# A change to a kernel

A Trainium2 kernel in raw Bass. Each change is traced through the code before it is run; then its result is given, and at the end why.

## The inputs

From the reference program:

~~~python
kernel_name = 'mk_macaron_d1_jaxref_r4_a535d3'
~~~

The reference program's inputs, by name, type and shape:

~~~text
L0_attn_x: float32 [1, 4096, 256]
L0_attn_WQ: float32 [16, 16, 256]
L0_attn_WK: float32 [16, 16, 256]
L0_attn_WV: float32 [16, 16, 256]
L0_attn_WO: float32 [16, 256, 16]
L0_ffn_W_exp: float32 [256, 1024]
L0_ffn_b_exp: float32 [1024]
L0_ffn_up_weights: float32 [10, 512, 2, 2]
L0_ffn_up_bias: float32 [1024]
L0_ffn_down_weights: float32 [10, 512, 2, 2]
L0_ffn_W_con: float32 [1024, 256]
L0_ffn_b_con: float32 [256]
L0_ffn_down_bias: float32 [256]
~~~

## The kernel

This version passes the check below. Parts that the changes do not touch are left out, as marked.

~~~python
import concourse.bass as bass
from concourse import mybir
from contextlib import ExitStack
f32 = mybir.dt.float32
bf16 = mybir.dt.bfloat16
ALU = mybir.AluOpType
ACT = mybir.ActivationFunctionType
AX = mybir.AxisListType
S, D, H, DH = 4096, 256, 16, 16
HID, STAGES = 1024, 10
P = 128
TILE = 512
NT = S // TILE
NB = S // P
BT = TILE // P
DK = D // P
HB = HID // P
INNER = 7
DV = DH + 1
PARTS = 3
GROUPS = 6
SC = GROUPS * DH
SM = SC + PARTS
EPS = 1e-5
CH = [(j, c) for j in range(NT - 1, -1, -1) for c in range(j, -1, -1)]
# ... lines 26 to 31 stand in the diff
Q32 = 32
def w_offset(s):
    return 32 * (2 ** s - 1)
W_LEN = w_offset(INNER)
INNER_DMAS = sum(min(HB, P // 2 ** (s + 1)) for s in range(INNER))
def program(nc, x, w_exp_t, up_w, up_b, down_w, w_con, b_con, down_b, wq, wk, wv, wo, out):
    ctx = ExitStack()
    with ctx:
        def sb(name, shape, dt=f32):
            return ctx.enter_context(nc.sbuf_tensor(name, shape, dt))
        def sem(name):
            return ctx.enter_context(nc.semaphore(name))
        X = sb("X", [P, NB, D])
        OA = sb("OA", [P, NB, D])
        V = sb("V", [P, NB, H, DV])
        QK = sb("QK", [P, 4 * S // 2])
        PG = sb("PG", [P, HB, TILE])
        PB = [[PG[:, 4 * i + 2 * k:4 * i + 2 * k + 2, :] for k in range(2)] for i in range(2)]
        SEL = sb("SEL", [P, Q32])
        VH = sb("VH", [P, NB, DV])
        MU = sb("MU", [P, DK, HID])
        MD = sb("MD", [P, HB, D])
        WQ, WK, WV, WO = (sb(n, [P, DK, D]) for n in ("WQ", "WK", "WV", "WO"))
        XN = sb("XN", [P, BT, D])
        XT = sb("XT", [P, DK, TILE])
# ... lines 57 to 62 stand in the diff
        ident = sb("ident", [P, P])
        identb = sb("identb", [P, P], bf16)
        beta = sb("beta", [P, INNER])
# ... lines 66 to 69 left out
        GB = sb("GB", [P, HB])
        OB = sb("OB", [P, D])
        OB2 = REST[0][:, 0:D]
        BNS = sb("BNS", [P, NB, 6])
        LN = sb("LN", [P, 4, NB])
        MEAN = sb("MEAN", [P, NB])
        RSTD = sb("RSTD", [P, NB])
        MXP = sb("MXP", [P, NB, NT])
        NEGM = sb("NEGM", [P, 3, NB // 2])
        MP = sb("MP", [P, 2, PARTS, NB // 2], bf16)
        MROW = [sb(f"MROW{i}", [PARTS * NB // 2, P], bf16) for i in range(2)]
        RC = sb("RC", [P, BT])
# ... lines 82 to 89 stand in the diff
        g_ = G[:, :, :].rearrange("p a b -> p (a b)")
        def fold_scratch(t):
            o = W_LEN
# ... lines 93 to 104 left out
        scratch = {n: nc.dram_tensor(f"{n}_parts", [PARTS, H * DH, S], bf16).ap() for n in "qk"}
# ... lines 106 to 109 left out
        a_up, a_down = sem("a_up"), sem("a_down")
        fold_ps, fold_ev, mix_a, mix_v, mu_ps, mu_ev = (
            sem(n) for n in ("fold_ps", "fold_ev", "mix_a", "mix_v", "mu_ps", "mu_ev"))
        at_ps, at_ev, md_ps, md_ev, gb_rdy, ob_rdy = (
# ... lines 114 to 119 stand in the diff
        parts_out = [sem(f"parts_out{i}") for i in range(2)]
        v_ps, v_ev = sem("v_ps"), sem("v_ev")
        att_init = sem("att_init")
        ld_cur = [sem(f"ld_cur{t}") for t in range(NT)]
        ld_nxt = [sem(f"ld_nxt{t}") for t in range(NT)]
# ... lines 125 to 128 left out
        pv_done = sem("pv_done")
        vh_rdy, mx_ps, mx_red, m_step, m_rdy, mt_ps, mt_ev = (
            sem(n) for n in ("vh_rdy", "mx_ps", "mx_red", "m_step", "m_rdy", "mt_ps", "mt_ev"))
        ot_ev, os_ps, os_ev, ot_ps = sem("ot_ev"), sem("os_ps"), sem("os_ev"), sem("ot_ps")
# ... lines 133 to 138 stand in the diff
            return bass.ds(t * BT, BT) if not isinstance(t, int) else slice(t * BT, (t + 1) * BT)
        def block_at(t, b):
            return bass.ds(t * BT + b, 1) if not isinstance(t, int) else slice(t * BT + b, t * BT + b + 1)
        def inner_product(eng, F, link):
            cur = F["a"][1]
            for s in range(INNER):
# ... lines 145 to 148 left out
                xa, xb = F["xa"][:, 0:HB * n], F["xb"][:, 0:HB * n]
# ... lines 150 to 187 left out
        def _(sp):
# ... lines 189 to 215 left out
                inner_weights(down_w, FD["w"], s, in_down)
            for i in range(2):
                sp.dma_start(WC[i].rearrange("p (b d) -> p b d", d=D),
# ... lines 219 to 232 stand in the diff
                def part(name, p0, n, rep):
                    s = scratch[name][p0:p0 + n, hs, ts]
                    return s.to_broadcast([rep, DH, TILE]) if rep > 1 else s
                for dst, name, r0, p0, n, rep in (
# ... lines 237 to 243 stand in the diff
                c0 = (1 - g) * (S // 2)
# ... lines 245 to 257 stand in the diff
                    sp.wait_ge(st_ps[1], h * NCH + LAST[j] + 1)
                    sp.sem_inc(passed[3], 1)
                    load_slice(CK, CQ, h + 1, j, ld_cur[j])
# ... lines 261 to 266 left out
                    if j == 3:
                        load_m(2 * h + 2, 0)
            with sp.Fori(0, H - 2) as h:
# ... lines 270 to 279 stand in the diff
        @block.gpsimd
        def _(pool):
            seq = [0]
# ... lines 283 to 300 left out
            pool.sem_inc(a_down, 1)
            pool.sem_inc(parts_done, FREE_REST)
            def add_bias(t, n):
                pool.wait_ge(xn_rdy, n + 1)
# ... lines 305 to 317 stand in the diff
                                            ALU.subtract).then_inc(parts_done, 1)
            def copy_v(h, j, done):
                pool.wait_ge(pv_done, done + FREE_PB)
                pool.sem_inc(passed[0], 1)
# ... lines 322 to 343 left out
            for j in range(NT - 1, 0, -1):
                nc.gpsimd.tensor_copy(VH[:, j * BT:(j + 1) * BT, :],
                                      V[:, j * BT:(j + 1) * BT, 0, :]).then_inc(vh_rdy, 1)
            with pool.Fori(0, H - 1) as h:
# ... lines 348 to 354 stand in the diff
            act.sem_inc(v_ev, FREE_V)
            for b in range(HB):
                act.wait_ge(fold_ps, b + 1)
                nc.scalar.activation(T0[:, b, :], bank(b, BW), ACT.Copy).then_inc(fold_ev, 1)
# ... lines 359 to 373 left out
            for i in range(2):
                act.wait_ge(at_ps, i + 1)
                nc.scalar.activation(AT[:, i * 512:(i + 1) * 512], bank(4 + i), ACT.Copy).then_inc(at_ev, 1)
            for i in range(4):
# ... lines 378 to 408 stand in the diff
                j, c = CH[n]
                act.wait_ge(pv_done, h * NCH + n + 1)
                for half in range(2):
# ... lines 412 to 428 left out
                        take_sums(h, j)
            with act.Fori(0, H - 1) as h:
# ... lines 431 to 444 stand in the diff
            def link(ins):
                seq[0] += 1
                ins.then_inc(dve_seq, 1)
                dve.wait_ge(dve_seq, seq[0])
# ... lines 449 to 457 left out
            for s in range(INNER):
                v = ident[:, :].rearrange("p (h b l) -> p h b l", b=2, l=2 ** s)[:, :, 1, :]
                last = nc.vector.tensor_reduce(beta[:, s:s + 1], v, AX.XY, ALU.add)
# ... lines 461 to 466 left out
            def stats(t, b):
                nc.vector.bn_stats(BNS[:, block_at(t, b), :].rearrange("p o s -> p (o s)"),
                                   X[:, block_at(t, b), :].rearrange("p o d -> p (o d)")).then_inc(bns_done, 1)
            for t in range(NT):
# ... lines 471 to 494 stand in the diff
                        dve.wait_ge(mix_v, HB * (k + 3 * down))
                    dve.wait_ge(mix_a, HB * 3 * down + i + 1)
                    nc.vector.scalar_tensor_tensor(mix_dst(down, k, b), mix_src(down, k, ib), wb,
                                                   TT[:, b, 0:D if down else BW], ALU.mult, ALU.add
# ... lines 499 to 503 left out
            nc.vector.tensor_tensor(GB[:, :], T1[:, :, D], UB[:, :], ALU.add).then_inc(gb_rdy, 1)
            dve.wait_ge(in_bias, 32)
            link(nc.vector.tensor_tensor(OB[:, :], OB[:, :], OB2[:, :], ALU.add))
            nc.vector.tensor_scalar(OB[:, :], OB[:, :], 0.5, None, ALU.mult).then_inc(ob_rdy, 1)
# ... lines 508 to 580 stand in the diff
                r = [NEGM[:, k, :] for k in range(3)]
                mp = [MP[:, grp, k, :] for k in range(PARTS)]
                def step(ins, k):
                    ins.then_inc(m_step, 1)
                    dve.wait_ge(m_step, i * 5 + k)
                dve.wait_ge(mx_red, g * NMX + (LAST[4] + 1) * BT * (1 - grp) + NMX * grp + FREE_MX)
                step(nc.vector.tensor_reduce(r[0], MXP[:, (1 - grp) * nb:(2 - grp) * nb, :], AX.X, ALU.max,
                                             negate=True), 1)
                step(nc.vector.tensor_copy(mp[0], r[0]), 2)
                step(nc.vector.tensor_tensor(r[1], r[0], mp[0], ALU.subtract), 3)
                step(nc.vector.tensor_copy(mp[1], r[1]), 4)
                step(nc.vector.tensor_tensor(r[2], r[1], mp[1], ALU.subtract), 5)
                nc.vector.tensor_copy(mp[2], r[2]).then_inc(m_rdy, 1)
            def take_rows(i, grp):
                dve.wait_ge(mt_ps, i + 1)
                nc.vector.tensor_copy(MROW[grp][:, :], PS[0:PARTS * NB // 2, 7 * 512 + 256:7 * 512 + 256 + P // 2].bitcast(bf16)
                                      ).then_inc(mt_ev, 1)
# ... lines 598 to 601 left out
            def take_o(h, j):
# ... lines 603 to 606 left out
                nc.vector.reciprocal(RC[:, :], O[:, :, DH]).then_inc(o_rc, 1)
                dve.wait_ge(o_rc, q + 1)
# ... lines 609 to 636 stand in the diff
                            take_rows(2 * h + 2, 0)
                    if s == TB_AT:
                        take_rows(2 * h + 1, 1)
                if more:
                    split_maxima(h + 1, 1)
# ... lines 642 to 654 stand in the diff
            pe.sem_inc(y_ps, 1)
            pe.sem_inc(pv_done, FREE_PB)
            pe.sem_inc(os_ps, 1)
# ... lines 658 to 664 left out
            for i in range(4):
                for k in range(4):
                    last = nc.tensor.transpose(PS[:, i * 512 + k * P:i * 512 + (k + 1) * P],
# ... lines 668 to 670 left out
            for i in range(2):
                for k in range(4):
                    b = 4 * i + k
                    last = nc.tensor.transpose(PS[:, (4 + i) * 512 + k * P:(4 + i) * 512 + (k + 1) * P],
# ... lines 675 to 678 left out
            for i in range(4):
                for k in range(2):
                    b = 2 * i + k
# ... lines 682 to 746 stand in the diff
            def scores(h, n, half):
                j, c = CH[n]
                if half == 0 and j == NT - 1:
                    pe.wait_ge(ld_cur[c], h * SLICE + SLICE)
# ... lines 751 to 784 left out
            def add_tiles(h, j, more):
# ... lines 786 to 792 left out
                for b in range(BT):
                    last = mm(PS[b * Q32:(b + 1) * Q32, 7 * 512:7 * 512 + P], SEL[:, :], OTS[:, b * P:(b + 1) * P],
                              start=True, stop=True, skip_group_check=True)
                last.then_inc(os_ps, 1)
            def turn_sums(h, j):
# ... lines 798 to 811 stand in the diff
                pe.wait_ge(m_rdy, i + 1)
                pe.sem_inc(passed[2], 1)
                nc.tensor.transpose(PS[0:PARTS * NB // 2, 7 * 512 + 256:7 * 512 + 256 + P // 2].bitcast(bf16),
                                    MP[:, grp, :, :].rearrange("p a b -> p (a b)"), identb[:, :]).then_inc(mt_ps, 1)
            def turn(h, more):
                for s in range(LAG, NCH + LAG):
                    hs, n = slot(h, s)
# ... lines 819 to 852 stand in the diff
            scores(0, 1, 1)
            values(0, 0, 0)
            values(0, 0, 1)
# ... lines 856 to 869 stand in the diff
    import concourse.bacc as bacc
    from concourse.bass_utils import run_bass_kernel_spmd
# ... lines 872 to 894 left out
~~~

## The check

Each version is built for the chip and then run in the instruction-level simulator with its race detector on. The run must end, and the outputs must be finite and agree with the reference within bounds. A version can fail by a data race, a semaphore race, a deadlock, NaN or inf, wrong values, a read of memory that it has not written, or a refusal by the build. The simulator fills memory that was never written with NaN and refuses most reads of bytes that still belong to an earlier tile.

## Change 1, to the kernel above

~~~diff
--- before.py
+++ after.py
@@ -26,6 +26,9 @@
 NCH = len(CH)
 LAST = {j: max(n for n, (a, _) in enumerate(CH) if a == j) for j in range(NT)}
 NMX = NCH * BT
+MX0 = [[(CH.index((j, c)), qs) for c in range(j, -1, -1) for qs in range(BT)] for j in range(NT)]
+MX0_START = [sum(len(m) for m in MX0[:j]) for j in range(NT)]
+MX0_FIRST = BT * BT
 SLICE = 6 * 16
 LAG = 2
 TB_AT, TA_AT = 4, 30
@@ -57,6 +60,7 @@
         G = PG
         SP3 = [sb(f"SP{i}", [P, PARTS, TILE], bf16) for i in range(2)]
         REST = [sb(f"REST{i}", [P, TILE]) for i in range(2)]
+        XN2A, XT2A = (OA[:, 4 * i:4 * i + 4, :] for i in range(2))
         OTS = XT[:, 0, :]
         OS = XN[:, 0, 0:P]
         MASK = sb("MASK", [P, TILE + 3 * P], bf16)
@@ -82,8 +86,13 @@
         PS = ctx.enter_context(nc.psum_tensor("PS", [P, 8 * 512], f32))
         def bank(b, n=512):
             return PS[:, b * 512:b * 512 + n]
+        def y_half(b):
+            return PS[:, 6 * 512 + (b % 2) * D:6 * 512 + (b % 2 + 1) * D]
         def qk(i):
             return QK[:, i * (S // 2):(i + 1) * (S // 2)].bitcast(bf16)
+        XN2B = QK[:, 0:BT * D].rearrange("p (b d) -> p b d", b=BT)
+        XT2B = QK[:, BT * D:2 * BT * D].rearrange("p (k t) -> p k t", k=DK)
+        XT2A = XT2A.rearrange("p a b -> p (a b)").rearrange("p (k t) -> p k t", k=DK)
         CK, CQ, NK, NQ = (qk(i) for i in range(4))
         oa = OA[:, :, :].rearrange("p a b -> p (a b)")
         vv = V[:, :, :, :].rearrange("p a b c -> p (a b c)")
@@ -114,6 +123,7 @@
             sem(n) for n in ("at_ps", "at_ev", "md_ps", "md_ev", "gb_rdy", "ob_rdy"))
         bns_done, ln_step, var_rdy, std_rdy = sem("bns_done"), sem("ln_step"), sem("var_rdy"), sem("std_rdy")
         xn_rdy, tr_ps, xt_rdy, xb_rdy = sem("xn_rdy"), sem("tr_ps"), sem("xt_rdy"), sem("xb_rdy")
+        or_rdy = sem("or_rdy")
         h_ps, gelu_done, y_ps, y_ev = sem("h_ps"), sem("gelu_done"), sem("y_ps"), sem("y_ev")
         qk_ps, hi_done, rest_done, mid_done, parts_done = (
             sem(n) for n in ("qk_ps", "hi_done", "rest_done", "mid_done", "parts_done"))
@@ -133,6 +143,23 @@
         o_rc, o_ev, out_done = sem("o_rc"), sem("o_ev"), sem("out_done")
         passed = [sem(f"passed_{e}") for e in ("pool", "dve", "pe", "sp")]
         FREE_Y, FREE_H, FREE_QK, FREE_REST, FREE_V, FREE_MX, FREE_O, FREE_PB = 2, 4, 4, 2, 2, 2, 1, 2
+        def seq_f(t):
+            return 2 * t - 1 if t else 0
+        def seq_p(t):
+            return 2 * t + 2 if t < NT - 1 else 2 * NT - 1
+        def seq_w(t):
+            return 2 * NT + 2 * t
+        def seq_f2(t):
+            return 2 * NT + 2 * t + 1
+        def y_w(t):
+            return NT + 2 * t - 1
+        def y_f2(t):
+            return NT + 2 * t + 2
+        Y_W0, Y_LAST = NT, 3 * NT - 1
+        def mx0_beside(t):
+            late = [(t - 2, i) for i in range(MX0_FIRST, len(MX0[t - 2]))] if t >= 2 else []
+            soon = [(t - 1, i) for i in range(min(MX0_FIRST, len(MX0[t - 1])))] if 1 <= t < NT else []
+            return late, soon
         x_v = x.rearrange("(t b p) d -> t p b d", p=P, b=BT)
         out_v = out.rearrange("(t b p) d -> t p b d", p=P, b=BT)
         def tile_blocks(t):
@@ -219,14 +246,6 @@
                              w_con[i * 512:(i + 1) * 512, :].rearrange("(b p) d -> p b d", p=P)).then_inc(in_wc, 16)
             for d, w in ((WQ, wq), (WK, wk), (WV, wv), (WO, wo)):
                 sp.dma_start(d[:, :, :], w.rearrange("(k p) n -> p k n", p=P)).then_inc(in_proj, 16)
-            with sp.Fori(0, NT) as t:
-                for w in range(4):
-                    sp.wait_ge(parts_done, t * 4 + w + 1 + FREE_REST)
-                    dst = scratch["q" if w < 2 else "k"][:, (w % 2) * P:(w % 2 + 1) * P, bass.ds(t * TILE, TILE)]
-                    sp.dma_start(dst.rearrange("a p t -> p a t"), SP3[w % 2][:, :, :]).then_inc(parts_out[w % 2], 16)
-            for i in range(2):
-                sp.wait_ge(parts_out[i], 16 * (2 * NT + 1))
-            sp.wait_ge(att_init, 2)
             def load_slice(kt, qt, h, j, sig):
                 ts = slice(j * TILE, (j + 1) * TILE)
                 hs = bass.ds(h * DH, DH) if not isinstance(h, int) else slice(h * DH, (h + 1) * DH)
@@ -237,7 +256,17 @@
                         (kt, "k", 0, 0, 3, 1), (kt, "k", 3, 0, 2, 1), (kt, "k", 5, 0, 1, 1),
                         (qt, "q", 0, 0, 1, 3), (qt, "q", 3, 1, 1, 2), (qt, "q", 5, 2, 1, 1)):
                     g = max(n, rep)
-                    sp.dma_start(dst[r0 * DH:(r0 + g) * DH, ts], part(name, p0, n, rep)).then_inc(sig, 16)
+                    if dst is not None:
+                        sp.dma_start(dst[r0 * DH:(r0 + g) * DH, ts], part(name, p0, n, rep)).then_inc(sig, 16)
+            for t in range(NT):
+                for w in range(4):
+                    sp.wait_ge(parts_done, t * 4 + w + 1 + FREE_REST)
+                    dst = scratch["q" if w < 2 else "k"][:, (w % 2) * P:(w % 2 + 1) * P, t * TILE:(t + 1) * TILE]
+                    sp.dma_start(dst.rearrange("a p t -> p a t"), SP3[w % 2][:, :, :]).then_inc(parts_out[w % 2], 16)
+                for i in range(2):
+                    sp.wait_ge(parts_out[i], 16 * (2 * t + 3))
+                load_slice(NK, NQ, 0, t, ld_nxt[t])
+                load_slice(CK, CQ, 0, t, ld_cur[t])
             def load_m(i, g):
                 sp.wait_ge(mt_ev, i + 1)
                 half = NB // 2
@@ -245,13 +274,13 @@
                 for p in range(PARTS):
                     sp.dma_start(CQ[SC + p:SC + p + 1, c0:c0 + S // 2], MROW[g][p * half:(p + 1) * half, :]
                                  ).then_inc(m_ld[g], 16)
-            for j in range(NT - 1, -1, -1):
-                load_slice(NK, NQ, 0, j, ld_nxt[j])
-            for j in range(NT - 1, -1, -1):
-                load_slice(CK, CQ, 0, j, ld_cur[j])
-            for j in range(NT - 1, -1, -1):
-                sp.wait_ge(mx_ps, BT * LAST[j] + BT)
-                load_slice(NK, NQ, 1, j, ld_nxt[j])
+            sp.wait_ge(mx_ps, MX0_START[NT - 1])
+            for j in range(NT - 1):
+                load_slice(None, NQ, 1, j, ld_nxt[j])
+            for c in range(NT - 1, -1, -1):
+                sp.wait_ge(mx_ps, MX0_START[NT - 1] + BT * (NT - c))
+                load_slice(NK, None, 1, c, ld_nxt[c])
+            load_slice(None, NQ, 1, NT - 1, ld_nxt[NT - 1])
             load_m(0, 0)
             def head_loads(h, more):
                 for j in range(NT - 1, -1, -1):
@@ -270,10 +299,13 @@
                 head_loads(h, True)
             head_loads(H - 2, False)
             load_m(2 * H - 1, 1)
-            with sp.Fori(0, NT) as t:
-                sp.wait_ge(y_ev, (t + 2 * NT) * BT + BT + FREE_Y)
+            with sp.Fori(0, NT - 1) as t:
+                sp.wait_ge(y_ev, y_f2(t) * BT + BT + FREE_Y)
                 sp.dma_start(out.rearrange("(b p) d -> p b d", p=P)[:, bass.ds(t * BT, BT), :],
                              X[:, bass.ds(t * BT, BT), :]).then_inc(out_done, 16)
+            sp.wait_ge(y_ev, 3 * NT * BT + FREE_Y)
+            sp.dma_start(out.rearrange("(b p) d -> p b d", p=P)[:, NB - BT:NB, :], X[:, NB - BT:NB, :]
+                         ).then_inc(out_done, 16)
             sp.wait_ge(out_done, 16 * NT)
             for g in range(2):
                 sp.wait_ge(m_ld[g], 48 * H)
@@ -305,13 +337,12 @@
                 nc.gpsimd.tensor_tensor(X[:, tile_blocks(t), :], X[:, tile_blocks(t), :],
                                         OB[:, :].unsqueeze(1).to_broadcast([P, BT, D]), ALU.add).then_inc(xb_rdy, 1)
             pool.wait_ge(ob_rdy, 1)
-            with pool.Fori(0, NT) as t:
-                add_bias(t, t)
-            with pool.Fori(0, NT) as t:
-                for w in range(4):
-                    u = t * 4 + w
+            for t in range(NT + 1):
+                if t < NT:
+                    add_bias(t, seq_f(t))
+                for u in range((t - 1) * 4, t * 4) if t else ():
+                    w = u % 4
                     pool.wait_ge(rest_done, u + 1 + FREE_QK)
-                    pool.sem_inc(passed[0], 1)
                     nc.gpsimd.tensor_copy(SP3[w % 2][:, 1, :], REST[w % 2][:, :]).then_inc(mid_done, 1)
                     pool.wait_ge(mid_done, u + 1)
                     nc.gpsimd.tensor_tensor(SP3[w % 2][:, 2, :], REST[w % 2][:, :], SP3[w % 2][:, 1, :],
@@ -348,7 +379,7 @@
                 head_masks(h, True)
             head_masks(H - 1, False)
             with pool.Fori(0, NT) as t:
-                add_bias(t, t + 3 * NT)
+                add_bias(t, t + 2 * NT)
         @block.scalar
         def _(act):
             act.sem_inc(gelu_done, FREE_H)
@@ -378,31 +409,35 @@
                 act.wait_ge(md_ps, i + 1)
                 nc.scalar.activation(MD[:, 2 * i:2 * i + 2, :].rearrange("p a b -> p (a b)"), bank(4 + i), ACT.Copy,
                                      scale=0.5).then_inc(md_ev, 1)
-            def std(k):
+            def std(k, cols):
                 act.wait_ge(var_rdy, k + 1)
-                nc.scalar.activation(LN[:, 3, :], LN[:, 2, :], ACT.Sqrt).then_inc(std_rdy, 1)
+                nc.scalar.activation(LN[:, 3, cols], LN[:, 2, cols], ACT.Sqrt).then_inc(std_rdy, 1)
             def gelus(n, y):
                 act.wait_ge(y_ps, y * BT + 1)
                 for b in range(HB):
                     act.wait_ge(h_ps, n * HB + b + 1)
                     nc.scalar.activation(G[:, b, :], bank(2 + b % 4), ACT.Gelu, bias=GB[:, b:b + 1]
                                          ).then_inc(gelu_done, 1)
-            std(0)
+            std(0, slice(0, NB))
             act.wait_ge(gb_rdy, 1)
             act.wait_ge(md_ev, 4)
-            with act.Fori(0, NT) as t:
-                gelus(t, t)
-            std(1)
-            with act.Fori(0, NT) as t:
+            def project(t):
                 for w in range(4):
                     act.wait_ge(parts_out[w % 2], (t * 2 + w // 2) * 16 + 16)
                     act.wait_ge(qk_ps, t * 4 + w + 1)
                     nc.scalar.activation(SP3[w % 2][:, 0, :], bank(2 + w), ACT.Copy).then_inc(hi_done, 1)
                 for b in range(BT):
                     act.wait_ge(v_ps, t * BT + b + 1)
-                    nc.scalar.activation(V[:, bass.ds(t * BT + b, 1), :, 0:DH].rearrange("p o h v -> p (o h) v"),
-                                         bank(6 + b % 2, D).rearrange("p (h v) -> p h v", v=DH), ACT.Copy
+                    nc.scalar.activation(V[:, t * BT + b, :, 0:DH],
+                                         y_half(b).rearrange("p (h v) -> p h v", v=DH), ACT.Copy
                                          ).then_inc(v_ev, 1)
+            for t in range(NT + 1):
+                if t:
+                    std(t, slice(0, BT))
+                if t < NT:
+                    gelus(t, t)
+                if t:
+                    project(t - 1)
             act.sem_inc(exp_done[0], 1)
             act.sem_inc(exp_done[1], 1)
             def exps(h, n):
@@ -431,14 +466,17 @@
                 turn(h, True)
             turn(H - 1, False)
             def o_rows(t):
-                act.wait_ge(tr_ps, t + 2 * NT)
-                nc.scalar.activation(XN[:, :, :], OA[:, tile_blocks(t), :], ACT.Copy).then_inc(xn_rdy, 1)
+                if not isinstance(t, int):
+                    act.wait_ge(tr_ps, seq_w(t - 1) + 1)
+                nc.scalar.activation(XN2B[:, :, :], OA[:, tile_blocks(t), :], ACT.Copy).then_inc(or_rdy, 1)
             act.wait_ge(o_ev, H * NT + FREE_O)
-            with act.Fori(0, NT) as t:
-                o_rows(t)
-            std(2)
-            with act.Fori(0, NT) as t:
-                gelus(t + NT, t + 2 * NT)
+            o_rows(0)
+            std(NT + 1, slice(0, BT))
+            with act.Fori(0, NT - 1) as t:
+                o_rows(t + 1)
+                gelus(t + NT, y_f2(t) - 1)
+                std(t + NT + 2, slice(0, BT))
+            gelus(2 * NT - 1, Y_LAST)
         @block.vector
         def _(dve):
             seq = [0]
@@ -471,24 +509,25 @@
                 dve.wait_ge(x_in[t], 16)
                 for b in range(BT):
                     stats(t, b)
-            def finish_stats(k):
+            def finish_stats(k, cols, w, done, before_std=()):
                 def step(ins, n):
                     ins.then_inc(ln_step, 1)
-                    dve.wait_ge(ln_step, 6 * k + n)
-                me, mo = BNS[:, :, 1], BNS[:, :, 4]
-                ve, vo = BNS[:, :, 2], BNS[:, :, 5]
-                dve.wait_ge(bns_done, NB * (k + 1))
-                nc.vector.tensor_tensor(LN[:, 0, :], me, mo, ALU.add)
-                step(nc.vector.tensor_tensor(LN[:, 1, :], me, mo, ALU.subtract), 1)
-                nc.vector.tensor_scalar(MEAN[:, :], LN[:, 0, :], 0.5, None, ALU.mult)
-                step(nc.vector.tensor_tensor(LN[:, 2, :], LN[:, 1, :], LN[:, 1, :], ALU.mult), 2)
-                step(nc.vector.tensor_tensor(LN[:, 0, :], ve, vo, ALU.add), 3)
-                step(nc.vector.tensor_scalar(LN[:, 1, :], LN[:, 0, :], 1.0 / D, EPS, ALU.mult, ALU.add), 4)
-                nc.vector.scalar_tensor_tensor(LN[:, 2, :], LN[:, 2, :], 0.25, LN[:, 1, :], ALU.mult, ALU.add
-                                               ).then_inc(var_rdy, 1)
+                    dve.wait_ge(ln_step, 5 * k + n)
+                L = [LN[:, i, 0:w] for i in range(4)]
+                me, mo = BNS[:, cols, 1], BNS[:, cols, 4]
+                ve, vo = BNS[:, cols, 2], BNS[:, cols, 5]
+                dve.wait_ge(bns_done, done)
+                nc.vector.tensor_tensor(L[0], me, mo, ALU.add)
+                step(nc.vector.tensor_tensor(L[1], me, mo, ALU.subtract), 1)
+                nc.vector.tensor_scalar(MEAN[:, cols], L[0], 0.5, None, ALU.mult)
+                step(nc.vector.tensor_tensor(L[2], L[1], L[1], ALU.mult), 2)
+                step(nc.vector.tensor_tensor(L[0], ve, vo, ALU.add), 3)
+                step(nc.vector.tensor_scalar(L[1], L[0], 1.0 / D, EPS, ALU.mult, ALU.add), 4)
+                nc.vector.scalar_tensor_tensor(L[2], L[2], 0.25, L[1], ALU.mult, ALU.add).then_inc(var_rdy, 1)
+                for item in before_std:
+                    maximum0(*item)
                 dve.wait_ge(std_rdy, k + 1)
-                step(nc.vector.reciprocal(RSTD[:, :], LN[:, 3, :]), 5)
-                step(nc.vector.tensor_copy(LN[:, 0, :], RSTD[:, :]), 6)
+                step(nc.vector.reciprocal(RSTD[:, cols], L[3]), 5)
             def mix_v_side(down):
                 for i, (k, b, ia, ib, wa, wb) in enumerate(mix_steps(down)):
                     if b == 0 and (k or down):
@@ -508,73 +547,90 @@
             dve.wait_ge(mu_ps, 4)
             dve.wait_ge(gb_rdy, 1)
             mix_v_side(1)
-            finish_stats(0)
-            def normalize(t, n):
-                if not (isinstance(n, int) and n == 0):
-                    dve.wait_ge(tr_ps, n)
+            finish_stats(0, slice(0, NB), NB, NB)
+            def normalize(dst, t, before):
+                if before is not None:
+                    dve.wait_ge(tr_ps, before)
                 for b in range(BT):
                     last = nc.vector.tensor_scalar(
-                        XN[:, b, :], X[:, block_at(t, b), :].rearrange("p o d -> p (o d)"),
+                        dst[:, b, :], X[:, block_at(t, b), :].rearrange("p o d -> p (o d)"),
                         MEAN[:, block_at(t, b)], RSTD[:, block_at(t, b)], ALU.subtract, ALU.mult)
                 last.then_inc(xn_rdy, 1)
-            def take_transposed(n):
-                dve.wait_ge(tr_ps, n + 1)
+            def take_transposed(dst, seq):
+                dve.wait_ge(tr_ps, seq + 1)
                 for k in range(DK):
-                    last = nc.vector.tensor_copy(XT[:, k, :], bank(k))
+                    last = nc.vector.tensor_copy(dst[:, k, :], bank(k))
                 last.then_inc(xt_rdy, 1)
-            def residual(t, y, bias, with_stats):
-                if bias is not None:
-                    dve.wait_ge(xb_rdy, bias + 1)
+            def residual_block(t, y, b, beside=()):
+                for item in beside:
+                    maximum0(*item)
+                dve.wait_ge(y_ps, y * BT + b + 2)
+                xb = X[:, block_at(t, b), :].rearrange("p o d -> p (o d)")
+                nc.vector.tensor_tensor(xb, y_half(b), xb, ALU.add).then_inc(y_ev, 1)
+            def residual_stats(t, y):
                 for b in range(BT):
-                    dve.wait_ge(y_ps, y * BT + b + 2)
-                    xb = X[:, block_at(t, b), :].rearrange("p o d -> p (o d)")
-                    nc.vector.tensor_tensor(xb, bank(6 + b % 2, D), xb, ALU.add).then_inc(y_ev, 1)
-                if with_stats:
-                    for b in range(BT):
-                        dve.wait_ge(y_ev, y * BT + b + 1 + FREE_Y)
-                        stats(t, b)
-            def ffn(n0, y0, bias0, with_stats):
-                normalize(0, n0)
-                take_transposed(n0)
-                with dve.Fori(0, NT - 1) as t:
-                    normalize(t + 1, t + n0 + 1)
-                    take_transposed(t + n0 + 1)
-                    residual(t, t + y0, t + bias0, with_stats)
-                residual(NT - 1, NT - 1 + y0, NT - 1 + bias0, with_stats)
-            ffn(0, 0, 0, True)
-            nc.vector.memset(V[:, :, :, DH:DV], 1.0)
-            dve.wait_ge(xn_rdy, NT)
-            finish_stats(1)
-            def rests(t):
+                    dve.wait_ge(y_ev, y * BT + b + 1 + FREE_Y)
+                    stats(t, b)
+            def rests(t, beside=()):
                 for w in range(4):
+                    for item in beside[3 * w:3 * w + 3]:
+                        maximum0(*item)
                     u = t * 4 + w
                     dve.wait_ge(hi_done, u + 1)
                     dve.wait_ge(parts_done, u + 1)
                     nc.vector.tensor_tensor(REST[w % 2][:, :], bank(2 + w), SP3[w % 2][:, 0, :], ALU.subtract
                                             ).then_inc(rest_done, 1)
-            normalize(0, NT)
-            take_transposed(NT)
-            with dve.Fori(0, NT - 1) as t:
-                rests(t)
-                normalize(t + 1, t + NT + 1)
-                take_transposed(t + NT + 1)
-            rests(NT - 1)
-            nc.vector.memset(CK[96:SM, :], 1.0).then_inc(att_init, 1)
-            dve.wait_ge(v_ev, NT * BT + FREE_V)
-            nc.vector.memset(bank(6), 0.0).then_inc(att_init, 1)
-            def maximum(g, n, qs):
+            def maximum0(j, i):
+                n, qs = MX0[j][i]
+                maximum(MX0_START[j] + i, n, qs, 7)
+            def maximum(seq, n, qs, b):
                 j, c = CH[n]
-                dve.wait_ge(mx_ps, g * NMX + n * BT + qs + 1)
+                dve.wait_ge(mx_ps, seq + 1)
                 dst = MXP[:, BT * j + qs, c:c + 1]
                 if j == c:
                     w = (qs + 1) * P
-                    s = bank(4 + qs % 2, w)
+                    s = bank(b, w)
                     dve.sem_inc(passed[1], 1)
                     nc.vector.tensor_tensor_reduce(out=s, in0=s, in1=MASK[:, 3 * P - qs * P:3 * P - qs * P + w],
                                                    scale=1.0, scalar=-3e38, op0=ALU.add, op1=ALU.max,
                                                    accum_out=dst).then_inc(mx_red, 1)
                 else:
-                    nc.vector.tensor_reduce(dst, bank(4 + qs % 2), AX.X, ALU.max).then_inc(mx_red, 1)
+                    nc.vector.tensor_reduce(dst, bank(b), AX.X, ALU.max).then_inc(mx_red, 1)
+            dve.wait_ge(at_ps, 2)
+            nc.vector.memset(V[:, :, :, DH:DV], 1.0)
+            normalize(XN, 0, None)
+            take_transposed(XT, seq_f(0))
+            for t in range(NT + 1):
+                late, soon = mx0_beside(t)
+                if t:
+                    finish_stats(t, slice((t - 1) * BT, t * BT), BT, NB + t * BT, late[0:2] if t < NT else ())
+                    normalize(XN2A, t - 1, seq_p(t - 2) + 1 if t > 1 else None)
+                if t < NT:
+                    for item in late[2:3]:
+                        maximum0(*item)
+                if t + 1 < NT:
+                    normalize(XN, t + 1, seq_f(t) + 1)
+                if t < NT:
+                    for item in late[3:6]:
+                        maximum0(*item)
+                if t:
+                    take_transposed(XT2A, seq_p(t - 1))
+                    if t < NT:
+                        for item in late[6:]:
+                            maximum0(*item)
+                    rests(t - 1, late if t == NT else ())
+                if t + 1 < NT:
+                    take_transposed(XT, seq_f(t + 1))
+                if t < NT:
+                    dve.wait_ge(xb_rdy, t + 1)
+                    for b in range(BT):
+                        residual_block(t, t, b, soon[BT * b:BT * b + BT])
+                    residual_stats(t, t)
+            nc.vector.memset(CK[96:SM, :], 1.0).then_inc(att_init, 1)
+            for i, (n, qs) in enumerate(MX0[NT - 1]):
+                maximum(MX0_START[NT - 1] + i, n, qs, 4 + qs % 2)
+            dve.wait_ge(v_ev, NT * BT + FREE_V)
+            nc.vector.memset(bank(6), 0.0).then_inc(att_init, 1)
             def split_maxima(g, grp):
                 i = 2 * g + grp
                 nb = NB // 2
@@ -609,28 +665,25 @@
                 hs = slice(h * DH, (h + 1) * DH) if isinstance(h, int) else bass.ds(h * DH, DH)
                 nc.vector.tensor_tensor(OA[:, j * BT:(j + 1) * BT, hs], O[:, :, 0:DH],
                                         RC[:, :].unsqueeze(2).to_broadcast([P, BT, DH]), ALU.mult).then_inc(o_ev, 1)
-            for n in range(NCH):
-                for qs in range(BT):
-                    maximum(0, n, qs)
-                if n == LAST[4]:
-                    split_maxima(0, 0)
-                if n == TA_AT - LAG:
-                    take_rows(0, 0)
+            split_maxima(0, 0)
+            take_rows(0, 0)
             split_maxima(0, 1)
+            def head_maximum(g, n, qs):
+                maximum(g * NMX + n * BT + qs, n, qs, 4 + qs % 2)
             def turn(h, more):
                 for s in range(LAG, NCH + LAG):
                     done = chain(h, s)
                     if more:
-                        maximum(h + 1, s - LAG, 0)
+                        head_maximum(h + 1, s - LAG, 0)
                     for d in done:
                         take_added(*d)
                     if more:
-                        maximum(h + 1, s - LAG, 1)
+                        head_maximum(h + 1, s - LAG, 1)
                     for d in done:
                         take_o(*d)
                     if more:
-                        maximum(h + 1, s - LAG, 2)
-                        maximum(h + 1, s - LAG, 3)
+                        head_maximum(h + 1, s - LAG, 2)
+                        head_maximum(h + 1, s - LAG, 3)
                         if s - LAG == LAST[4]:
                             split_maxima(h + 1, 0)
                         if s == TA_AT:
@@ -642,13 +695,27 @@
             with dve.Fori(0, H - 1) as h:
                 turn(h, True)
             turn(H - 1, False)
-            take_transposed(2 * NT)
+            def projected(t, y):
+                for b in range(BT):
+                    residual_block(t, y, b)
+                residual_stats(t, y)
+                finish_stats(t + NT + 1, tile_blocks(t), BT, 2 * NB + t * BT + BT)
+            take_transposed(XT2B, seq_w(0))
+            projected(0, Y_W0)
+            normalize(XN, 0, None)
+            take_transposed(XT, seq_f2(0))
             with dve.Fori(0, NT - 1) as t:
-                residual(t, t + NT, None, True)
-                take_transposed(t + 2 * NT + 1)
-            residual(NT - 1, 2 * NT - 1, None, True)
-            finish_stats(2)
-            ffn(3 * NT, 2 * NT, NT, False)
+                take_transposed(XT2B, seq_w(t + 1))
+                projected(t + 1, y_w(t + 1))
+                normalize(XN, t + 1, seq_f2(t) + 1)
+                dve.wait_ge(xb_rdy, t + NT + 1)
+                for b in range(BT - 1):
+                    residual_block(t, y_f2(t), b)
+                take_transposed(XT, seq_f2(t + 1))
+                residual_block(t, y_f2(t), BT - 1)
+            dve.wait_ge(xb_rdy, 2 * NT)
+            for b in range(BT):
+                residual_block(NT - 1, Y_LAST, b)
         @block.tensor
         def _(pe):
             mm = nc.tensor.matmul
@@ -682,65 +749,98 @@
                     last = mm(PS[:, (4 + i) * 512 + k * D:(4 + i) * 512 + (k + 1) * D], AT[:, b * P:(b + 1) * P],
                               T1[:, b, 0:D], start=True, stop=True)
                 last.then_inc(md_ps, 1)
-            def transposes(n):
-                pe.wait_ge(xn_rdy, n + 1)
-                if not (isinstance(n, int) and n == 0):
-                    pe.wait_ge(xt_rdy, n)
+            def transposes(src, src_rdy, n, seq):
+                pe.wait_ge(src_rdy, n + 1)
+                if not (isinstance(seq, int) and seq == 0):
+                    pe.wait_ge(xt_rdy, seq)
                 for k in range(DK):
                     for b in range(BT):
                         last = nc.tensor.transpose(PS[:, k * 512 + b * P:k * 512 + (b + 1) * P],
-                                                   XN[:, b, k * P:(k + 1) * P], ident[:, :])
+                                                   src[:, b, k * P:(k + 1) * P], ident[:, :])
                 last.then_inc(tr_ps, 1)
-            def up(n, x):
-                pe.wait_ge(xt_rdy, x + 1)
-                for b in range(HB):
-                    pe.wait_ge(gelu_done, n * HB + b + 1)
-                    for k in range(DK):
-                        last = mm(bank(2 + b % 4), MU[:, k, b * P:(b + 1) * P], XT[:, k, :],
-                                  start=(k == 0), stop=(k == DK - 1))
-                    last.then_inc(h_ps, 1)
-            def y_out(y, lhs, rhs, nk):
-                for b in range(BT):
-                    pe.wait_ge(y_ev, y * BT + b + 1)
-                    for k in range(nk):
-                        last = mm(bank(6 + b % 2, D), lhs[:, k, b * P:(b + 1) * P], rhs[:, k, :],
-                                  start=(k == 0), stop=(k == nk - 1))
-                    last.then_inc(y_ps, 1)
-            def down(n, y):
-                pe.wait_ge(gelu_done, n * HB + HB + FREE_H)
-                y_out(y, G, MD, HB)
-            def ffn(n0, x0, y0):
-                transposes(x0)
-                with pe.Fori(0, NT - 1) as t:
-                    up(t + n0, t + x0)
-                    transposes(t + x0 + 1)
-                    down(t + n0, t + y0)
-                up(NT - 1 + n0, NT - 1 + x0)
-                down(NT - 1 + n0, NT - 1 + y0)
+            def up_block(b):
+                for k in range(DK):
+                    last = mm(bank(2 + b % 4), MU[:, k, b * P:(b + 1) * P], XT[:, k, :],
+                              start=(k == 0), stop=(k == DK - 1))
+                last.then_inc(h_ps, 1)
+            def y_block(b, lhs, rhs, nk, beside=()):
+                for k in range(nk):
+                    last = mm(y_half(b), lhs[:, k, b * P:(b + 1) * P], rhs[:, k, :],
+                              start=(k == 0), stop=(k == nk - 1))
+                    if k % 2:
+                        for item in beside[k // 2:k // 2 + 1]:
+                            maximum0(*item)
+                last.then_inc(y_ps, 1)
+            def maximum0(j, i):
+                seq = MX0_START[j] + i
+                if i == 0:
+                    pe.wait_ge(ld_nxt[j], SLICE)
+                pe.wait_ge(mx_red, seq + FREE_MX)
+                maximum(seq, *MX0[j][i], 7)
+            def maximum(seq, n, qs, b):
+                j, c = CH[n]
+                w = (qs + 1) * P if j == c else TILE
+                mm(bank(b, w), NQ[0:SC, (BT * j + qs) * P:(BT * j + qs + 1) * P],
+                   NK[0:SC, c * TILE:c * TILE + w], start=True, stop=True).then_inc(mx_ps, 1)
             pe.wait_ge(mu_ev, 4)
             pe.wait_ge(md_ev, 4)
-            ffn(0, 0, 0)
             pe.wait_ge(in_proj, 64)
-            def project(t):
-                pe.wait_ge(xt_rdy, t + NT + 1)
-                for w in range(4):
-                    pe.wait_ge(rest_done, t * 4 + w + 1)
-                    for k in range(DK):
-                        last = mm(bank(2 + w), (WQ if w < 2 else WK)[:, k, (w % 2) * P:(w % 2 + 1) * P], XT[:, k, :],
-                                  start=(k == 0), stop=(k == DK - 1))
-                    last.then_inc(qk_ps, 1)
-                for b in range(BT):
-                    pe.wait_ge(v_ev, t * BT + b + 1)
-                    for k in range(DK):
-                        last = mm(bank(6 + b % 2, D), XT[:, k, b * P:(b + 1) * P], WV[:, k, :],
-                                  start=(k == 0), stop=(k == DK - 1))
-                    last.then_inc(v_ps, 1)
-            transposes(NT)
-            with pe.Fori(0, NT - 1) as t:
-                project(t)
-                transposes(t + NT + 1)
-            project(NT - 1)
+            transposes(XN, xn_rdy, seq_f(0), seq_f(0))
+            for t in range(NT + 1):
+                late, soon = mx0_beside(t)
+                if t < NT:
+                    pe.wait_ge(xt_rdy, seq_f(t) + 1)
+                    for b in range(HB):
+                        if t and b == 6:
+                            transposes(XN2A, xn_rdy, seq_p(t - 1), seq_p(t - 1))
+                        if b < 4 and t >= 2:
+                            pe.wait_ge(rest_done, (t - 2) * 4 + b + 1 + FREE_QK)
+                        else:
+                            pe.wait_ge(gelu_done, t * HB + b + 1)
+                        up_block(b)
+                        for item in late[b:b + 1]:
+                            maximum0(*item)
+                else:
+                    transposes(XN2A, xn_rdy, seq_p(t - 1), seq_p(t - 1))
+                if t:
+                    pe.wait_ge(xt_rdy, seq_p(t - 1) + 1)
+                    for w in range(4):
+                        if t < NT:
+                            pe.wait_ge(gelu_done, t * HB + w + HB + 1)
+                        else:
+                            pe.wait_ge(rest_done, (t - 2) * 4 + w + 1 + FREE_QK)
+                        for k in range(DK):
+                            last = mm(bank(2 + w), (WQ if w < 2 else WK)[:, k, (w % 2) * P:(w % 2 + 1) * P],
+                                      XT2A[:, k, :], start=(k == 0), stop=(k == DK - 1))
+                        last.then_inc(qk_ps, 1)
+                        if t == NT:
+                            for item in late[3 * w:3 * w + 3]:
+                                maximum0(*item)
+                if t + 1 < NT:
+                    transposes(XN, xn_rdy, seq_f(t + 1), seq_f(t + 1))
+                if t:
+                    for b in range(BT):
+                        if b < 2:
+                            pe.wait_ge(y_ev, (t - 1) * BT + b + 2 + 1 + FREE_Y)
+                        else:
+                            pe.wait_ge(v_ev, (t - 1) * BT + b + 1)
+                        for k in range(DK):
+                            last = mm(y_half(b), XT2A[:, k, b * P:(b + 1) * P], WV[:, k, :],
+                                      start=(k == 0), stop=(k == DK - 1))
+                        last.then_inc(v_ps, 1)
+                if t < NT:
+                    pe.wait_ge(gelu_done, t * HB + HB + FREE_H)
+                    for b in range(BT):
+                        if b < 2 and t:
+                            pe.wait_ge(v_ev, (t - 1) * BT + b + 3 + FREE_V)
+                        else:
+                            pe.wait_ge(y_ev, t * BT + b + 1)
+                        y_block(b, G, MD, HB, soon[BT * b:BT * b + BT])
             pe.wait_ge(rest_done, 4 * NT + FREE_QK)
+            pe.wait_ge(ld_nxt[NT - 1], SLICE)
+            for i, (n, qs) in enumerate(MX0[NT - 1]):
+                pe.wait_ge(mx_red, MX0_START[NT - 1] + i + 1)
+                maximum(MX0_START[NT - 1] + i, n, qs, 4 + qs % 2)
             pe.wait_ge(v_ev, NT * BT + FREE_V)
             pe.wait_ge(att_init, 2)
             pe.wait_ge(const_rdy, 3)
@@ -798,14 +898,12 @@
                 q = h * NT + (NT - 1 - j)
                 pe.wait_ge(os_ev, q + 2)
                 nc.tensor.transpose(PS[:, 7 * 512 + P:7 * 512 + 2 * P], OS[:, :], ident[:, :]).then_inc(ot_ps, 1)
-            def maximum(g, n, qs):
+            def head_maximum(g, n, qs):
                 j, c = CH[n]
                 if qs == 0 and j == NT - 1:
                     pe.wait_ge(ld_nxt[c], g * SLICE + SLICE)
-                w = (qs + 1) * P if j == c else TILE
                 pe.wait_ge(mx_red, g * NMX + n * BT + qs + 1)
-                mm(bank(4 + qs % 2, w), NQ[0:SC, (BT * j + qs) * P:(BT * j + qs + 1) * P],
-                   NK[0:SC, c * TILE:c * TILE + w], start=True, stop=True).then_inc(mx_ps, 1)
+                maximum(g * NMX + n * BT + qs, n, qs, 4 + qs % 2)
             def rows(i, grp, evacuated):
                 if evacuated is not None:
                     pe.wait_ge(o_ev, evacuated)
@@ -819,34 +917,30 @@
                     ahead = s < NCH or more
                     done = chain(h, s)
                     if more:
-                        maximum(h + 1, s - LAG, 0)
+                        head_maximum(h + 1, s - LAG, 0)
                     if ahead:
                         scores(hs, n, 0)
                     for d in done:
                         add_tiles(*d, more)
                     if more:
-                        maximum(h + 1, s - LAG, 1)
+                        head_maximum(h + 1, s - LAG, 1)
                     if ahead:
                         scores(hs, n, 1)
                     for d in done:
                         turn_sums(*d)
                     if more:
-                        maximum(h + 1, s - LAG, 2)
+                        head_maximum(h + 1, s - LAG, 2)
                     if s <= NCH or more:
                         values(*slot(h, s - 1), 0)
                     if more:
-                        maximum(h + 1, s - LAG, 3)
+                        head_maximum(h + 1, s - LAG, 3)
                     if s <= NCH or more:
                         values(*slot(h, s - 1), 1)
                     if more and s == TA_AT:
                         rows(2 * h + 2, 0, h * NT + 4 + FREE_O)
                     if s == TB_AT:
                         rows(2 * h + 1, 1, h * NT + FREE_O)
-            for n in range(NCH):
-                for qs in range(BT):
-                    maximum(0, n, qs)
-                if n == TA_AT - LAG:
-                    rows(0, 0, None)
+            rows(0, 0, None)
             scores(0, 0, 0)
             scores(0, 0, 1)
             scores(0, 1, 0)
@@ -856,14 +950,32 @@
             with pe.Fori(0, H - 1) as h:
                 turn(h, True)
             turn(H - 1, False)
-            transposes(2 * NT)
+            def y_blocks(y, blocks, lhs, rhs, nk):
+                for b in blocks:
+                    pe.wait_ge(y_ev, y * BT + b + 1)
+                    y_block(b, lhs, rhs, nk)
+            def up2(t, ahead):
+                pe.wait_ge(xt_rdy, seq_f2(t) + 1)
+                for b in range(HB):
+                    if b == 6 and ahead:
+                        transposes(XN2B, or_rdy, t + 1, seq_w(t + 1))
+                    pe.wait_ge(gelu_done, (t + NT) * HB + b + 1)
+                    up_block(b)
+            transposes(XN2B, or_rdy, 0, seq_w(0))
+            pe.wait_ge(xt_rdy, seq_w(0) + 1)
+            y_blocks(Y_W0, range(BT), XT2B, WO, DK)
+            transposes(XN, xn_rdy, 2 * NT, seq_f2(0))
             with pe.Fori(0, NT - 1) as t:
-                pe.wait_ge(xt_rdy, t + 2 * NT + 1)
-                y_out(t + NT, XT, WO, DK)
-                transposes(t + 2 * NT + 1)
-            pe.wait_ge(xt_rdy, 3 * NT)
-            y_out(2 * NT - 1, XT, WO, DK)
-            ffn(NT, 3 * NT, 2 * NT)
+                up2(t, True)
+                pe.wait_ge(xt_rdy, seq_w(t + 1) + 1)
+                y_blocks(y_w(t + 1), range(BT), XT2B, WO, DK)
+                pe.wait_ge(gelu_done, (t + NT) * HB + HB + FREE_H)
+                y_blocks(y_f2(t), range(BT - 1), G, MD, HB)
+                transposes(XN, xn_rdy, t + 2 * NT + 1, seq_f2(t + 1))
+                y_blocks(y_f2(t), range(BT - 1, BT), G, MD, HB)
+            up2(NT - 1, False)
+            pe.wait_ge(gelu_done, 2 * NT * HB + FREE_H)
+            y_blocks(Y_LAST, range(BT), G, MD, HB)
 def kernel(L0_attn_x, L0_attn_WQ, L0_attn_WK, L0_attn_WV, L0_attn_WO, L0_ffn_W_exp, L0_ffn_b_exp,
            L0_ffn_up_weights, L0_ffn_up_bias, L0_ffn_down_weights, L0_ffn_W_con, L0_ffn_b_con, L0_ffn_down_bias):
     import numpy as np
~~~

### Trace

1. The hunks, in order.
- MX0 tables: head-0 maxima ordered by tile; `MX0_FIRST` = 16.
- `XN2A`, `XT2A` alias OA blocks 0-3 and 4-7.
- `y_half(b)`: both halves in bank 6; `XN2B`, `XT2B` alias QK columns 0-2047.
- New semaphore `or_rdy`; index helpers `seq_*`, `y_*`, `mx0_beside`.
- SP: parts stores and head-0 loads per tile; `att_init` wait removed; head-1 loads regated on `mx_ps`; output stores re-indexed.
- Pool: `add_bias` interleaved with the splits; final `add_bias(t, t + 2 * NT)`.
- ACT: `std` per tile, `project` after `gelus`, `o_rows` into XN2B.
- DVE: per-tile stats, `residual_block` on `y_half`, `maximum0` in bank 7, V memset moved, fused tail.
- PE: FFN, projection and maxima interleaved; fused WO/FFN2.

2. The bank mapping. Before, y and v blocks used `bank(6 + b % 2, D)`, so alternate blocks sat in banks 6 and 7. Now `y_half(0)` is columns 3072-3327 and `y_half(1)` is 3328-3583. Bank 6 spans 3072-3583, so both halves lie in it, over all 128 partitions. Do the waits keep PE out of bank 6 while another engine reads the other half?

3. Semaphore bases. `pe.sem_inc(y_ps, 1)` starts `y_ps` at 1. `FREE_Y` = 2 and the wait `y_ev, y * BT + b + 1 + FREE_Y` in `residual_stats` put `y_ev` at 2 to start; the line that pre-increments it is left out. `act.sem_inc(v_ev, FREE_V)` starts `v_ev` at 2.

4. First trip, t = 0, the down projection. `soon` is empty because t < 1.
- PE b=0: `pe.wait_ge(y_ev, t * BT + b + 1)` needs 1, met. Eight matmuls write half 0; `y_ps` becomes 2.
- DVE b=0: `dve.wait_ge(xb_rdy, 1)`, then `y_ps >= 2`, then `tensor_tensor(xb, y_half(0), xb, ALU.add)` reads bank 6; `y_ev` becomes 3.
- PE b=1: needs `y_ev >= 2`, met by the initial credit alone. Eight matmuls write half 1 of bank 6.
- DVE's read of half 0 waits only for block 0; PE's write of half 1 waits for nothing from DVE. No line orders the two in either direction.
- PE b=2 needs `y_ev >= 3`, the read of block 0; the read of block 1 (`y_ps >= 3`) is free to run beside this write into half 0.
The Trainium skill's "PSUM — Partial Sum Buffer" states that a TensorE write and a VectorE or ScalarE access to one bank and quadrant collide even at disjoint columns, and that guards must go by bank. This is an unordered PE write against a DVE read in bank 6.

5. Same question for the values, t = 1. PE b=0 waits `y_ev >= 0+0+2+1+2 = 5`, meaning three reads done (blocks 0-2). The DVE read of block 3 in half 1 brings `y_ev` to 6, so it may still run while PE writes half 0. PE b=1 waits `y_ev >= 6`, nothing on `v_ev`, while ACT reads `y_half(0)` after `v_ps >= 1`. Then the t = 1 down block b=0 waits `v_ev >= 0+0+3+2 = 5`, three copies done, leaving ACT's read of half 1 open. The waits protect addresses and never the bank; t = 4, t = 7 and every `y_blocks` call of the tail repeat the pattern.

6. Do the accumulation bits break values? Each block's group opens with `start=(k == 0)` and closes before the next block's first matmul. The interleaved `maximum0` matmuls go to bank 7, a different bank. A later `start` clears bits and not data, so the finished half keeps its sum and no wrong value follows from this.

7. Can anything stop the run before step 4? PE: `transposes(XN, xn_rdy, 0, 0)` waits `xn_rdy >= 1`, given by `normalize(XN, 0, None)`. DVE `take_transposed(XT, 0)` waits `tr_ps >= 1` and gives `xt_rdy` = 1. The up blocks at t = 0 wait `gelu_done >= b + 1` from a credit of 4; ACT `gelus(0, 0)` waits `y_ps >= 1`, met. `normalize(XN, 1, 1)` gives `xn_rdy` = 2, which `transposes(..., seq_f(1) = 1, 1)` needs. `gelu_done >= 12` arrives after eight Gelus. Pool `add_bias(0, 0)` waits `xn_rdy >= 1` and gives `xb_rdy` = 1. The path to the bank-6 accesses is open.

8. The moved V memset. `vv` is a flat view of V, possibly fold scratch; its uses are left out. `dve.wait_ge(at_ps, 2)` precedes the memset, and the readers it must follow cannot be traced from the printed lines.

9. `finish_stats` counts. Five `step` calls now match `5 * k + n`. Does `normalize` see a fresh RSTD? Step 5 waits for the reciprocal before it. `bns_done` needs 32 + 4t, supplied by `residual_stats(t - 1)`. `std(t, slice(0, BT))` reads the columns that `L[2]` writes with w = 4.

10. Order of `xn_rdy`. DVE issues XN0 (1), XN1 (2), then at t = 1 XN2A of tile 0 (3) and XN2 (4). `seq_p(0) + 1` = 3 and `seq_f(2) + 1` = 4 agree. At the end `seq_f(7)` = 13, `seq_p(6)` = 14, `seq_p(7)` = 15, total 16. The tail's `add_bias(t, t + 16)` waits 17 + t, which `normalize(XN, t)` supplies.

11. Bank 7 maxima. PE waits `mx_red >= seq + FREE_MX`, meaning all earlier reductions done, so the single bank is serialized. The first item of `MX0[7]` waits `mx_red >= 113` with 112 items before it and credit 2, and writes bank 4, apart from bank 7. These close.

12. Removed `sp.wait_ge(att_init, 2)`. SP's slice loads write rows 0-95 of CK; the memset writes `CK[96:SM]`, disjoint partitions. QK is not printed under another use before the loads; the fold scratch lines are left out.

13. SP and parts. `parts_out[i] >= 16 * (2t + 3)` covers both stores of tile t with the credit of 16 before `load_slice` reads scratch. Pool's removed `sem_inc(passed[0], 1)` sat between a wait and a copy; the Trainium skill does not say what it served, and its effect would come at t = 1, after step 4.

14. Tail aliases. `o_rows` writes XN2B over CK after `o_ev >= H * NT + FREE_O`, the last attention output, and later trips wait `tr_ps >= seq_w(t - 1) + 1`. `y_w(1)` = 9 and `y_f2(0)` = 10 follow `Y_W0` = 8. `y_f2(6)` = 22 precedes `Y_LAST` = 23. The counts fit.

15. Weighing. The bank-6 conflict of step 4 is missing its ordering on every schedule, appears on the first tile, and is reached without a block (step 7). It recurs in step 5. The V memset and the removed `passed[0]` increment are only possible faults on unseen lines. The riskiest new access is the PE write to `y_half(1)` under `y_ev >= 2`, and no printed line closes it. The forecast is a PSUM bank conflict reported as a data race.

Verdict before the run: it fails with a data race (chance of passing: 30 in 100).

### Result

The version failed with a data race.

~~~text
PsumBankConflict: PSUM bank conflict (core 0): DVE READ(PS) and the earlier PE WRITE(PS) both use PSUM bank 6, partitions 0-31, and nothing orders them: the earlier instruction is PE instruction #88 and engine DVE is only synchronized with PE instructions through #80.
Prior Instruction I-4746 :  PE Matmult out=[dt.float32@PS_set+3328:[[4096, 128], [1, 256]]] in=[dt.float32@MD_set+1792:[[2048, 128], [1, 256]], dt.float32@PG_set+3712:[[4096, 128], [1, 128]]] start_tensor_calc=False stop_tensor_calc=True tile_size=(128, 128) tile_position=(0, 0)  update:S[y_ps]++1
Current Instruction I-2652 : DVE TensorTensor wait:S[y_ps]>=2 out=[dt.float32@X_set:[[8192, 128], [1, 256]]] in=[dt.float32@PS_set+3072:[[4096, 128], [1, 256]], dt.float32@X_set:[[8192, 128], [1, 256]]] op=AluOpType.add  update:S[y_ev]++1
~~~

## Trying a fix

Steps 4 and 5 of the trace found this. The PE write at PS+3328 is half 1 from instruction #88; the DVE read at PS+3072, held by y_ps>=2, is half 0, both bank 6. Each write must wait for the preceding block's reader, tail included.

~~~diff
--- before.py
+++ after.py
@@ -821,8 +821,8 @@
                 if t:
                     for b in range(BT):
-                        if b < 2:
-                            pe.wait_ge(y_ev, (t - 1) * BT + b + 2 + 1 + FREE_Y)
+                        if b == 0:
+                            pe.wait_ge(y_ev, t * BT + FREE_Y)
                         else:
-                            pe.wait_ge(v_ev, (t - 1) * BT + b + 1)
+                            pe.wait_ge(v_ev, (t - 1) * BT + b + FREE_V)
                         for k in range(DK):
                             last = mm(y_half(b), XT2A[:, k, b * P:(b + 1) * P], WV[:, k, :],
@@ -832,8 +832,8 @@
                     pe.wait_ge(gelu_done, t * HB + HB + FREE_H)
                     for b in range(BT):
-                        if b < 2 and t:
-                            pe.wait_ge(v_ev, (t - 1) * BT + b + 3 + FREE_V)
+                        if b == 0 and t:
+                            pe.wait_ge(v_ev, t * BT + FREE_V)
                         else:
-                            pe.wait_ge(y_ev, t * BT + b + 1)
+                            pe.wait_ge(y_ev, t * BT + b + FREE_Y)
                         y_block(b, G, MD, HB, soon[BT * b:BT * b + BT])
             pe.wait_ge(rest_done, 4 * NT + FREE_QK)
@@ -953,5 +953,5 @@
             def y_blocks(y, blocks, lhs, rhs, nk):
                 for b in blocks:
-                    pe.wait_ge(y_ev, y * BT + b + 1)
+                    pe.wait_ge(y_ev, y * BT + b + FREE_Y)
                     y_block(b, lhs, rhs, nk)
             def up2(t, ahead):
~~~

With a credit of 2, y_ev reaches y * BT + b + FREE_Y only after the previous block is read; v_ev does the same for the values, and each changeover waits for the other reader. DVE and ACT drain each block before needing the next, and the maxima beside a block are issued within it, so no cycle appears. The risk is a second fault on left-out lines: the mask's readiness, scratch aliases or the removed passed[0] increment. Chance of passing: 77 in 100.

The patched version failed with a data race.

~~~text
RaceCondition: Single-core race (core 0)
READ(MXP) without proper synchronization with prior op WRITE(MXP) which is DVE instruction #570, but this READ is only synchronized with DVE instructions through #569.
Prior Instruction I-3431 : DVE TensorReduce wait:S[mx_ps]>=143 out=[dt.float32@MXP_set+240:[[256, 128], [1, 1]]] in=[dt.float32@PS_set+2048:[[4096, 128], [1, 512]]] op=AluOpType.max axis=AxisListType.X  update:S[mx_red]++1
Current Instruction I-3437 : DVE TensorReduce wait:S[mx_red]>=106 out=[dt.float32@NEGM_set:[[48, 128], [1, 16]]] in=[dt.float32@MXP_set+128:[[256, 128], [8, 16], [1, 8]]] op=AluOpType.max axis=AxisListType.X negate=True  update:S[m_step]++1
~~~

### A second try, on top of the first

The first cause and patch held: the bank-6 conflict is gone, and a fault it hid now shows. The current DVE reduce reads MXP blocks 16-31 after mx_red>=106; the prior one writes MXP+240, block 30 column 0, after mx_ps>=143, so it is sequence 142, the maximum (7, 0), qs=2. split_maxima(0, 0) waits for (LAST[4] + 1) * BT + FREE_MX = 26 * 4 + 2 = 106. That suited CH order, where tiles 7 to 4 come first. The change orders head 0 by MX0, tiles 0 to 7, so tile 7 holds sequences 112-143. A repair must await all NMX = 144 maxima plus the credit, 146, for head 0 only; later heads keep CH order and interleave. Hence a wait at the call split_maxima(0, 0). split_maxima(0, 1) already waits for 146.

~~~diff
--- before.py
+++ after.py
@@ -666,4 +666,5 @@
                 nc.vector.tensor_tensor(OA[:, j * BT:(j + 1) * BT, hs], O[:, :, 0:DH],
                                         RC[:, :].unsqueeze(2).to_broadcast([P, BT, DH]), ALU.mult).then_inc(o_ev, 1)
+            dve.wait_ge(mx_red, NMX + FREE_MX)
             split_maxima(0, 0)
             take_rows(0, 0)
~~~

The new wait needs 144 reductions and the credit of 2, all issued by DVE before it, so it closes both outstanding writes, sequences 142 and 143, and cannot block. Every later head keeps its count. What remains is whether the attention start and the fused tail hide another slip, such as a use of V, XN2B or OA beside left-out lines; their printed counts agree. Chance of passing: 77 in 100.

The patched version passed the check.

The passing run confirms that both reported faults are closed and the moved memset and dropped increment survive; no chip ran it. The patch cures both. It keeps one y bank, giving up the overlap of one block's matmuls with the previous block's reader. The threshold inside `split_maxima` could be mended for head 0 instead. The credits of `y_ev` and `mx_red` rest on left-out lines, and no hunk of the first try was tested alone.

## Why change 1 failed

The bank rule that step 4 takes from the Trainium skill's "PSUM — Partial Sum Buffer" decides the first fault. Before the change `bank(6 + b % 2, D)` alternated banks 6 and 7, so waiting for block b-2 covered the bank.

The second rule: a count below the total stands for particular writes only while the order keeps them within it. The Trainium skill's "VectorE: DVE Perf Modes" adds that program order on DVE does not make a read after a write safe.

A chip would be harmed where the bank accesses overlap: `PSUM_COLLISION`, status 1004, and mostly wrong reads (not run).

The trace in hindsight. Step 4 decided the first failure, on the columns of step 2. Step 5 is false in one claim: DVE's read of block 3 of tile 0 cannot run beside the first v write at t = 1. `residual_stats(0, 0)` waits `y_ev >= 6` before `normalize(XN2A, 0, None)` raises `xn_rdy` to 3, and PE waits for that value in `transposes(XN2A, ...)` before the v blocks. The two conflicts with ACT's reads in that step stand, though no run reported them, since the first stopped earlier.

Step 11 checked how the maxima share bank 7 and missed who reads `MXP`: `split_maxima(0, 0)` kept a count made for the old order of head 0.

The credits of `y_ev` (step 3), `mx_red` (step 11) and `parts_out` (step 13) rested on left-out lines, as did steps 8 and 12. The patched version keeps the moved V memset, the dropped `att_init` wait on SP and the dropped `passed[0]` increment, and passed, so none of them fails this check.

To carry over. When a change packs two alternating PSUM buffers into column halves of one bank, recheck every wait by bank and quadrant: a credit of 2 that lets TensorE fill one buffer while VectorE or ScalarE reads the other is safe only across different banks or quadrants. When a change reorders the work behind a semaphore, recount every threshold on it.
